# A change to a kernel

A Trainium2 kernel in raw Bass for eight cores. Each change is traced through the code before it is run; then its result is given, and at the end why.

## The inputs

From the reference program:

~~~python
kernel_name = 'mk_prb_d1_jaxref_1024_ee5abd'
def setup_inputs(seed: int = 0):
    np.random.seed(seed)
    _w = jnp.asarray
    def _L0_attn_setup():
        import jax, jax.numpy as jnp
        import numpy as np
        E = 1024
        H = 16
        D = E // H
        K = 17
        SCALE = D ** (-0.5)
        MAX_DIST = float(K // 2)
        MASK_PENALTY = 10000.0
        def _ln(x, g, b, eps=1e-05):
            mu = jnp.mean(x, axis=-1, keepdims=True)
            var = jnp.mean(jnp.square(x - mu), axis=-1, keepdims=True)
            return (x - mu) * jax.lax.rsqrt(var + eps) * g + b
        key = jax.random.key(seed)
        ks = jax.random.split(key, 6)
        def s(k, shape, std):
            return jax.random.normal(k, shape, jnp.float32) * std
        return {'x': jax.random.normal(ks[0], (4, 2048, E), jnp.float32), 'Wq': s(ks[1], (E, E), E ** (-0.5)), 'Wkv': s(ks[2], (E, 2 * E), E ** (-0.5)), 'q_g': jnp.ones((D,), jnp.float32), 'q_b': jnp.zeros((D,), jnp.float32), 'k_g': jnp.ones((D,), jnp.float32), 'k_b': jnp.zeros((D,), jnp.float32), 'Wwin': s(ks[3], (E, 2 * H), 0.1 * E ** (-0.5)), 'bwin': jnp.zeros((2 * H,), jnp.float32), 'Wout': s(ks[4], (E, E), E ** (-0.5))}
    _L0_attn_in = _L0_attn_setup()
    def _L0_ffn_setup():
        import jax, jax.numpy as jnp
        import numpy as np
        MANT_BITS = 8
        _PWL_X = jnp.linspace(-4.0, 4.0, 33, dtype=jnp.float32)
        _PWL_Y = 0.5 * _PWL_X * (1.0 + jax.lax.erf(_PWL_X / jnp.sqrt(jnp.float32(2.0))))
        def float2fix(x, mantissa_bits):
            s = jnp.float32(2.0 ** mantissa_bits)
            q = jnp.round(x * s) / s
            return x + jax.lax.stop_gradient(q - x)
        def pwlin_gelu_basic(x, mantissa_bits_in, mantissa_bits_out):
            xq = float2fix(x, mantissa_bits_in)
            y = jnp.interp(xq, _PWL_X, _PWL_Y)
            y = jnp.where(xq > 4.0, xq, jnp.where(xq < -4.0, jnp.float32(0.0), y))
            return float2fix(y, mantissa_bits_out)
        key = jax.random.key(seed)
        k_x, k_w1, k_b1, k_w2, k_b2 = jax.random.split(key, 5)
        dim, ff_dim = (1024, 4096)
        B, S = (32, 512)
        sc1 = 1.0 / np.sqrt(dim)
        sc2 = 1.0 / np.sqrt(ff_dim)
        return {'x': jax.random.normal(k_x, (B, S, dim), dtype=jnp.float32), 'w1': jax.random.uniform(k_w1, (dim, ff_dim), jnp.float32, -sc1, sc1), 'b1': jax.random.uniform(k_b1, (ff_dim,), jnp.float32, -sc1, sc1), 'w2': jax.random.uniform(k_w2, (ff_dim, dim), jnp.float32, -sc2, sc2), 'b2': jax.random.uniform(k_b2, (dim,), jnp.float32, -sc2, sc2)}
    _L0_ffn_in = _L0_ffn_setup()
    _d = {
        "L0_attn_x": _L0_attn_in["x"],
        "L0_attn_Wq": _L0_attn_in["Wq"],
        "L0_attn_Wkv": _L0_attn_in["Wkv"],
        "L0_attn_q_g": _L0_attn_in["q_g"],
        "L0_attn_q_b": _L0_attn_in["q_b"],
        "L0_attn_k_g": _L0_attn_in["k_g"],
        "L0_attn_k_b": _L0_attn_in["k_b"],
        "L0_attn_Wwin": _L0_attn_in["Wwin"],
        "L0_attn_bwin": _L0_attn_in["bwin"],
        "L0_attn_Wout": _L0_attn_in["Wout"],
        "L0_ffn_w1": _L0_ffn_in["w1"],
        "L0_ffn_b1": _L0_ffn_in["b1"],
        "L0_ffn_w2": _L0_ffn_in["w2"],
        "L0_ffn_b2": _L0_ffn_in["b2"],
    }
    _x0 = _d["L0_attn_x"]
    _d["L0_attn_x"] = jax.random.normal(jax.random.fold_in(jax.random.key(seed), 1), (4, 4096, 1024), dtype=_x0.dtype)
    del _x0
    return _d
~~~

## The kernel

This version passes the check below. Parts that the changes do not touch are left out, as marked.

~~~python
import numpy as np
import ml_dtypes
from contextlib import ExitStack
import concourse.bass as bass
import concourse.mybir as mybir
from concourse.bass_utils import run_bass_kernel_spmd
F32 = mybir.dt.float32
BF16 = mybir.dt.bfloat16
I32 = mybir.dt.int32
I16 = mybir.dt.int16
AF = mybir.ActivationFunctionType
ALU = mybir.AluOpType
AX = mybir.AxisListType
B, L, E = 4, 4096, 1024
H, D = 16, 64
F = 4096
T = 2048
NT = 16
EC = 8
FC = 32
SEC = 512
WK = 48
# ... lines 23 to 27 left out
        self.sem, self.n = sem, 0
    def step(self, ins):
        ins.then_inc(self.sem, 1)
        self.n += 1
    def join(self, eng):
        eng.wait_ge(self.sem, self.n)
def build_nc():
# ... lines 35 to 54 left out
    v_s = nc.dram_tensor("v_s", [T + 16, E], BF16, kind="Internal").ap()
# ... lines 56 to 60 left out
    with ctx:
        def psalloc(name, shape, dt):
            return ctx.enter_context(nc.psum_tensor(name, shape, dt))
        def sem(name):
            return ctx.enter_context(nc.semaphore(name))
        def at(name, off, shape, dt):
            return nc.alloc_sbuf_tensor_at(name, shape, dt, offset=SB0 + off)
        XN, OT, QT, W1A, W1B, WORK, CONST = 0, 32768, 65536, 98304, 131072, 164096, 210176
        xnT = at("xnT", XN, [128, EC * T], BF16)
# ... lines 70 to 72 left out
        wq = at("wq", OT, [128, EC * E], BF16)
        wk = at("wk", OT + 16384, [128, EC * E], BF16)
        wv = at("wv", W1A, [128, EC * E], BF16)
        width = at("width", CONST, [128, NT * H], F32)
        nshp = at("nshp", CONST + 1024, [128, NT * H], F32)
        cI = at("cI", CONST + 2048, [128, 128], BF16)
        cR = at("cR", CONST + 2304, [128, WK], BF16)
# ... lines 80 to 82 left out
        PA = psalloc("PA", [128, 2048], F32)
        PT = psalloc("PT", [128, 2048], BF16)
        PB = psalloc("PB", [128, 1024], F32)
# ... lines 86 to 89 left out
        s_w = [sem("s_wq"), sem("s_wk"), sem("s_wv")]
# ... lines 91 to 94 left out
        g_raw = sem("g_raw")
        a_raw = sem("a_raw")
# ... lines 97 to 102 stand in the diff
        p_mm = sem("p_mm")
# ... lines 104 to 113 stand in the diff
        w_th = sem("w_th")
        c_vld = [sem("c_vld%d" % i) for i in range(3)]
        c_pad = sem("c_pad")
        c_arg = sem("c_arg")
        c_tanh = sem("c_tanh")
        c_sc = sem("c_sc")
        c_lg = sem("c_lg")
# ... lines 121 to 126 left out
        c_o = sem("c_o")
# ... lines 128 to 153 left out
        vraw, graw, araw = Raw(v_raw), Raw(g_raw), Raw(a_raw)
        NCONST = 8
        LO = W1A + 16384
        xr = [at("xr%d" % i, LO + 4096 * i, [128, E], F32) for i in range(3)]
        xn = [at("xn%d" % i, LO + 12288 + 2048 * i, [128, E], BF16) for i in range(2)]
# ... lines 159 to 165 stand in the diff
        bmean = [at("bmean%d" % i, SM + 512 + 128 * i, [128, 32], F32) for i in range(2)]
        bm2 = [at("bm2%d" % i, SM + 768 + 128 * i, [128, 32], F32) for i in range(2)]
        bvar = [at("bvar%d" % i, SM + 1024 + 128 * i, [128, 32], F32) for i in range(2)]
        bsd = [at("bsd%d" % i, SM + 1280 + 128 * i, [128, 32], F32) for i in range(2)]
        brs = [at("brs%d" % i, SM + 1536 + 128 * i, [128, 32], F32) for i in range(2)]
# ... lines 171 to 177 stand in the diff
        mskt = at("mskt", SM + 3200, [128, 16], F32)
        cep = at("cep", SM + 3264, [128, 1], F32)
        qgs = at("qgs", SM + 3296, [128, 1], F32)
        qbs = at("qbs", SM + 3328, [128, 1], F32)
# ... lines 182 to 222 stand in the diff
        def tslot(e):
            return PT[:, (e % 2) * 1024:(e % 2 + 1) * 1024]
        def heads(t, np_):
            return t[0:np_, :].rearrange("p (h d) -> p h d", d=D)
        with nc.Block(no_gpsimd_drain=True) as blk:
            @blk.sync
            def _(sync):
                def x_load(t):
                    if t >= 3:
                        sync.wait_ge(x_n, t - 2)
                    if t < NT:
# ... lines 234 to 255 stand in the diff
                             in_=Wq.rearrange("(kc p) j -> p kc j", p=128)).then_inc(s_w[0], 16)
                gp.dma_start(out=wk[:].rearrange("p (kc j) -> p kc j", j=E),
                             in_=Wkv.rearrange("(kc p) j -> p kc j", p=128)[:, :, 0:E]).then_inc(s_w[1], 16)
                gp.dma_start(out=wv[:].rearrange("p (kc j) -> p kc j", j=E),
                             in_=Wkv.rearrange("(kc p) j -> p kc j", p=128)[:, :, E:2 * E]).then_inc(s_w[2], 16)
                gp.dma_start(out=wwinb[:].rearrange("p (kc j) -> p kc j", j=2 * H),
                             in_=Wwin.rearrange("(kc p) j -> p kc j", p=128)).then_inc(s_wwin, 16)
                gp.memset(cg0[:], -48.0)
                gp.memset(cg1[:], -47.75)
# ... lines 265 to 273 stand in the diff
                    if b >= 1:
                        gp.dma_start(out=w2b[(b - 1) * 256:b * 256, :], in_=w2[(b - 1) * 256:b * 256, :]
                                     ).then_inc(s_w2b, 16)
            @blk.vector
            def _(v):
                def x_stats(t):
# ... lines 280 to 315 stand in the diff
                    v.scalar_tensor_tensor(bvar[b % 2][0:np_, 0:w], bssq[b % 2][0:np_, 0:w], 1.0 / D, m2,
                                           ALU.mult, ALU.subtract).then_inc(p_var, 1)
                def scale(b):
                    np_, w = (128, 32) if b < 16 else (16, 16)
                    v.wait_ge(p_sd, b + 1)
                    vraw.step(v.reciprocal(brs[b % 2][0:np_, 0:w], bsd[b % 2][0:np_, 0:w]))
                    vraw.join(v)
                    for k, u in enumerate(pair_units(b)):
# ... lines 324 to 367 stand in the diff
                v.tensor_tensor(kT[:].rearrange("p (kc t) -> p kc t", t=T + 16)[:, :, T + 8:T + 16],
                                htmp[:].rearrange("p (kc r) -> p kc r", r=16)[:, :, 8:16],
                                mskt[:, 8:16].unsqueeze(1).broadcast_to([128, EC, 8]), ALU.mult)
            @blk.scalar
            def _(a):
                def x_dev(t):
# ... lines 374 to 382 stand in the diff
                    if t < NT:
                        a.activation(xnT[:].rearrange("p (kc t) -> p kc t", t=T)[:, :, t * 128:(t + 1) * 128],
                                     tslot(e).rearrange("p (kc t) -> p kc t", t=128), AF.Copy).then_inc(t_cp, 1)
# ... lines 386 to 392 stand in the diff
                        a.activation(htmp[:], tslot(e)[:, 0:128], AF.Identity, bias=kbs[:], scale=kgs[:]
                                     ).then_inc(t_cp, 1)
                    elif p == 0:
                        a.activation(qT[:, t * E:(t + 1) * E], tslot(e), AF.Identity, bias=qbs[:], scale=qgs[:]
                                     ).then_inc(t_cp, 1)
                    else:
                        a.activation(kT[:].rearrange("p (kc t) -> p kc t", t=T + 16)[:, :, 8 + t * 128:136 + t * 128],
                                     tslot(e).rearrange("p (kc t) -> p kc t", t=128), AF.Identity, bias=kbs[:],
                                     scale=kgs[:]).then_inc(t_cp, 1)
                a.dma_start(out=cI[:], in_=ident).then_inc(s_id, 16)
                for dst, src in ((cR, Rmc), (qgs, qg2), (qbs, qb2), (kgs, kg2), (kbs, kb2),
                                 (b1s, b1c), (mskt, mskin), (bwb, bwin1)):
                    a.dma_start(out=dst[:], in_=src).then_inc(s_const, 16)
# ... lines 406 to 455 stand in the diff
                    if e >= 2:
                        pe.wait_ge(t_cp, e - 1)
                    for kc in range(EC):
                        if np_ == 128:
                            ins = pe.transpose(tslot(e)[:, kc * 128:(kc + 1) * 128], src[:, kc * 128:(kc + 1) * 128], cI[:])
                        else:
                            ins = pe.transpose(tslot(e)[:, kc * 16:(kc + 1) * 16],
                                               src[0:16, kc * 128:(kc + 1) * 128], cI[0:16, 0:16])
                    ins.then_inc(t_tr, 1)
                def x_transposes(t):
                    pe.wait_ge(x_n, t + 1)
                    transposes(ev_x[t], xn[t % 2], rows_of(t))
# ... lines 468 to 485 stand in the diff
                                ins = pe.matmul(slot(i)[0:m, s * 512:(s + 1) * 512], lhs,
# ... lines 487 to 550 stand in the diff
                                     in_=Wout.rearrange("(kc p) j -> p kc j", p=128)[:, :, 0:512]
# ... lines 552 to 557 stand in the diff
                    if n < NT:
                        v.wait_ge(c_sc, n + 1)
# ... lines 560 to 567 stand in the diff
                        vraw.step(v.reduce_sum(sme[m % 2][:], hj(lg[m % 3]), AX.X))
                    if n < NT:
                        v.wait_ge(c_lg, n + 1)
# ... lines 571 to 574 left out
                    if n < NT:
                        vraw.join(v)
                        v.tensor_tensor(hj(lg[n % 3]), hj(lg[n % 3]), over_j(nmx[n % 2][:]), ALU.add).then_inc(c_sh, 1)
                    if m >= 0:
# ... lines 579 to 581 left out
                        v.tensor_tensor(
                            pn[m % 2][:].rearrange("p (c a j) -> p a c j", a=2, j=64)[:, :, :, 0:WK],
# ... lines 584 to 595 stand in the diff
                        a.activation(lg[n % 3][:], lg[n % 3][:], AF.Exp).then_inc(c_exp, 1)
                    n = it - 2
                    if 0 <= n < NT:
# ... lines 599 to 601 left out
                        a.activation(pt[n % 2][:], ptr(n), AF.Copy).then_inc(c_pt, 1)
                    n = it - 3
# ... lines 604 to 628 stand in the diff
                        if n >= 2:
                            pe.wait_ge(c_pt, n - 1)
                        for c in range(8):
                            ins = pe.transpose(ptr(n)[:, c * 128:(c + 1) * 128], pn[n % 2][:, c * 128:(c + 1) * 128],
                                               cI[:])
                        ins.then_inc(c_ptr, 1)
                    n = it - 3
                    if 0 <= n < NT:
                        pe.wait_ge(c_pt, n + 1)
                        pe.wait_ge(c_vld[n % 3], 32 * (n // 3 + 1))
                        if n >= 1:
                            pe.wait_ge(c_o, n)
                        for ci in range(8):
                            for sub in range(4):
                                for par in range(2):
# ... lines 644 to 646 left out
                                    ins = pe.matmul(PB[p0:p0 + 64, q0:q0 + 32], vw[n % 3][p0:p0 + WK, v0:v0 + 64],
# ... lines 648 to 678 left out
        def ps1(g):
            return PB[:, (g % 2) * 512:(g % 2 + 1) * 512]
# ... lines 681 to 684 left out
        with nc.Block() as blk:
            @blk.sync
            def _(sync):
                def x_load(u):
                    if u >= 2:
                        sync.wait_ge(f_rst[u % 2], 16 * (u // 2))
                    sync.dma_start(out=xe[u % 2][:], in_=xm[rows(u % 16), (u // 16) * 512:(u // 16 + 1) * 512]
                                   ).then_inc(f_xld[u % 2], 16)
# ... lines 693 to 760 left out
            def _(pe):
                for s in range(NSEC + 1):
                    for i in range(FC):
                        if s < NSEC:
                            g = FC * s + i
                            if s == 0 and i % 4 == 0:
                                pe.wait_ge(f_w1ld[i // 4], 16)
# ... lines 768 to 774 stand in the diff
                            if i % 16 == 0:
                                pe.wait_ge(s_wo[i // 16], 16)
                            if i >= 2:
                                pe.wait_ge(f_silu, i - 1)
                            wo, tt = (woA, woB)[i // 16], i % 16
                            for kc in range(EC):
                                ins = pe.matmul(pso(i), oT[:, kc * T + tt * 128:kc * T + (tt + 1) * 128],
                                                wo[:, kc * 512:(kc + 1) * 512], start=(kc == 0), stop=(kc == EC - 1))
                            ins.then_inc(f_womm, 1)
# ... lines 784 to 793 left out
                        def step(r, fc, cc):
                            return pe.matmul(ps2(r), hid[(s - 1) % 2][:, (31 - fc) * 512 + r * 128:(31 - fc) * 512 + (r + 1) * 128],
                                             w2_of(cc)[:, (fc % 2) * 512:(fc % 2 + 1) * 512],
                                             start=(fc == 0), stop=(fc == FC - 1))
# ... lines 798 to 878 left out
            def _(a):
                a.wait_ge(f_b1, 1)
                for st in range(NG + 3):
# ... lines 882 to 899 left out
                    if g < NG:
# ... lines 901 to 904 left out
                        a.activation(ghi[g % 3][:], ix[g % 3][:], AF.Gelu, bias=cg1[:], scale=1.0 / 256.0).then_inc(f_act, 1)
                    if 1 <= st <= 32:
# ... lines 907 to 910 left out
                        a.activation(att[u % 4][:], pso(u), AF.Tanh).then_inc(f_silu_t, 1)
# ... lines 912 to 915 left out
            @blk.gpsimd
# ... lines 917 to 923 stand in the diff
                    if 2 <= st < 34:
                        u = st - 2
                        gp.wait_ge(f_silu, u + 1)
                        gp.wait_ge(f_xld[u % 2], 16 * (u // 2 + 1))
                        gp.tensor_tensor(xe[u % 2][:], att[u % 4][:], xe[u % 2][:], ALU.add).then_inc(f_r, 1)
                    gp.wait_ge(f_act, g + 1)
                    gp.tensor_tensor(ghi[g % 3][:], ghi[g % 3][:], glo[g % 3][:], ALU.subtract).then_inc(f_dg, 1)
    return nc
def kernel(L0_attn_x, L0_attn_Wq, L0_attn_Wkv, L0_attn_q_g, L0_attn_q_b,
           L0_attn_k_g, L0_attn_k_b, L0_attn_Wwin, L0_attn_bwin, L0_attn_Wout,
# ... lines 934 to 940 stand in the diff
    w2v = np.ascontiguousarray(np.asarray(L0_ffn_w2, dtype=np.float32))
    qg = np.asarray(L0_attn_q_g, np.float32)
# ... lines 943 to 985 left out
~~~

## The check

Each version is built for the chip and then run in the instruction-level simulator with its race detector on. The run must end, and the outputs must be finite and agree with the reference within bounds. A version can fail by a data race, a semaphore race, a deadlock, NaN or inf, wrong values, a read of memory that it has not written, or a refusal by the build. The simulator fills memory that was never written with NaN and refuses most reads of bytes that still belong to an earlier tile.

## Change 1, to the kernel above

~~~diff
--- before.py
+++ after.py
@@ -97,6 +97,7 @@
         x_ld = [sem("x_ld%d" % i) for i in range(3)]
         x_mv = sem("x_mv")
         x_sd = sem("x_sd")
+        x_bc = sem("x_bc")
         x_n = sem("x_n")
         t_tr = sem("t_tr")
         t_cp = sem("t_cp")
@@ -104,10 +105,15 @@
         p_silu = sem("p_silu")
         p_sq = sem("p_sq")
         p_ssq = sem("p_ssq")
+        p_mean = sem("p_mean")
         p_var = sem("p_var")
         p_sd = sem("p_sd")
         p_c = sem("p_c")
         p_n = sem("p_n")
+        v_mm = sem("v_mm")
+        v_th = sem("v_th")
+        v_out = sem("v_out")
+        v_halo = sem("v_halo")
         v_st = [sem("v_st0"), sem("v_st1")]
         w_mm = sem("w_mm")
         w_in = sem("w_in")
@@ -159,7 +165,7 @@
         sv = [at("sv%d" % i, WORK + 4096 * i, [128, E], F32) for i in range(4)]
         sq = [at("sq%d" % i, WORK + 16384 + 4096 * i, [128, E], F32) for i in range(2)]
         nb = [at("nb%d" % i, WORK + 24576 + 2048 * i, [128, E], BF16) for i in range(4)]
-        vst = [at("vst%d" % i, WORK + 32768 + 2048 * i, [128, E], BF16) for i in range(2)]
+        wtmp = at("wtmp", WORK + 32768, [128, E], F32)
         SM = WORK + 36864
         bsum = [at("bsum%d" % i, SM + 128 * i, [128, 32], F32) for i in range(2)]
         bssq = [at("bssq%d" % i, SM + 256 + 128 * i, [128, 32], F32) for i in range(2)]
@@ -171,7 +177,8 @@
         xst = [at("xst%d" % i, SM + 1792 + 64 * i, [128, 16], F32) for i in range(2)]
         xsd = [at("xsd%d" % i, SM + 1920 + 32 * i, [128, 1], F32) for i in range(2)]
         xrs = [at("xrs%d" % i, SM + 1984 + 32 * i, [128, 1], F32) for i in range(2)]
-        xnhf = at("xnhf", SM + 2048, [128, EC * 16], BF16)
+        xnb = [at("xnb%d" % i, SM + 2048 + 32 * i, [128, 1], F32) for i in range(2)]
+        xnhf = at("xnhf", WORK + 44544, [128, EC * 16], BF16)
         htmp = at("htmp", SM + 2304, [128, 128], BF16)
         wwinb = at("wwinb", SM + 2560, [128, EC * 2 * H], BF16)
         bwb = at("bwb", SM + 3072, [128, 2 * H], F32)
@@ -182,41 +189,31 @@
         kgs = at("kgs", SM + 3360, [128, 1], F32)
         kbs = at("kbs", SM + 3392, [128, 1], F32)
         cex = at("cex", SM + 3424, [128, 1], F32)
-        wtmp = sq[1]
-        NU = 50
-        def unit(i):
-            if i < 12:
-                return i // 4, i % 4
-            if i < 48:
-                return i % 3, i // 3
-            return i - 47, 16
-        def pair_end(b):
-            return 2 * b + 1 if b < 4 else (3 * b + 1 if b < 16 else 48)
-        ends = {pair_end(b): b for b in range(17)}
-        ln_of = {}
-        for i in range(NU):
-            if unit(i)[0] < 2:
-                ln_of[i] = len(ln_of)
+        units = [(0, t) for t in range(4)] + [(1, t) for t in range(4)]
+        units += [(p, t) for t in range(4, 15) for p in range(2)]
+        units += [(2, 0), (0, 15), (1, 15), (1, 16)]
+        NU = len(units)
+        UW = units.index((2, 0))
+        lns = [i for i in range(NU) if i != UW]
+        ln_of = {i: l for l, i in enumerate(lns)}
+        ends = {lns[min(2 * b + 1, 32)]: b for b in range(17)}
         def pair_units(b):
-            e = pair_end(b)
-            return [e] if b == 16 else [e - 1, e]
+            return lns[2 * b:2 * b + 2]
         def rows_of(t):
             return 128 if t < NT else 16
-        def due(i):
-            if i - 4 in ends:
-                return pair_units(ends[i - 4])[0]
-            if i - 5 in ends and ends[i - 5] < 16:
-                return pair_units(ends[i - 5])[1]
-            return None
+        due = {i: [] for i in range(NU + 6)}
+        for e, b in ends.items():
+            for k, u in enumerate(pair_units(b)):
+                due[e + 4 + k].append(u)
         ev_x = {t: t for t in range(4)}
         ev_n = {}
         n_ev = 4
-        for i in range(NU + 5):
-            if i % 3 == 1 and 4 <= (i + 2) // 3 <= 16:
-                ev_x[(i + 2) // 3] = n_ev
+        for i in range(NU + 6):
+            if i % 2 == 0 and 4 <= (i + 2) // 2 <= 16:
+                ev_x[(i + 2) // 2] = n_ev
                 n_ev += 1
-            if due(i) is not None:
-                ev_n[due(i)] = n_ev
+            for u in due[i]:
+                ev_n[u] = n_ev
                 n_ev += 1
         def slot(i):
             return (PA[:, 0:1024], PA[:, 1024:2048], PB[:, 0:1024])[i % 3]
@@ -234,22 +231,8 @@
                         sync.dma_start(out=xr[t % 3][:], in_=xm[t * 128:(t + 1) * 128, :]).then_inc(x_ld[t % 3], 16)
                     else:
                         sync.dma_start(out=xr[t % 3][0:16, :], in_=xh).then_inc(x_ld[t % 3], 16)
-                for t in range(7):
+                for t in range(17):
                     x_load(t)
-                for i in range(NU):
-                    p, t = unit(i)
-                    if i % 3 == 0 and 4 <= i // 3 + 1 <= 13:
-                        x_load(i // 3 + 4)
-                    if p == 2:
-                        vs = vst[t % 2]
-                        sync.wait_ge(p_silu, i + 1)
-                        if t < NT:
-                            sync.dma_start(out=v_s[8 + t * 128:8 + (t + 1) * 128, :], in_=vs[:]).then_inc(v_st[t % 2], 16)
-                        else:
-                            sync.dma_start(out=v_s[0:8, :], in_=vs[0:8, :]).then_inc(v_st[t % 2], 16)
-                            sync.dma_start(out=v_s[T + 8:T + 16, :], in_=vs[8:16, :]).then_inc(v_st[t % 2], 16)
-                sync.wait_ge(v_st[0], 16 * 10)
-                sync.wait_ge(v_st[1], 16 * 8)
             @blk.gpsimd
             def _(gp):
                 gp.dma_start(out=wq[:].rearrange("p (kc j) -> p kc j", j=E),
@@ -265,9 +248,9 @@
                 gp.memset(cex[:], 1e-5 / 65536.0)
                 gp.memset(cep[:], 1e-5).then_inc(s_set, 1)
                 for b in range(17):
-                    gp.wait_ge(p_var, b + 1)
+                    gp.wait_ge(p_mean, b + 1)
                     for k, u in enumerate(pair_units(b)):
-                        np_ = rows_of(unit(u)[1])
+                        np_ = rows_of(units[u][1])
                         s = heads(sv[ln_of[u] % 4], np_)
                         m = bmean[b % 2][0:np_, 16 * k:16 * k + 16]
                         gp.tensor_tensor(s, s, m.unsqueeze(2).broadcast_to([np_, H, D]), ALU.subtract).then_inc(p_c, 1)
@@ -280,36 +263,41 @@
                     np_ = rows_of(t)
                     xt, st = xr[t % 3][0:np_, :], xst[t % 2][0:np_, :]
                     v.wait_ge(x_ld[t % 3], 16 * (t // 3 + 1))
+                    if t >= 2:
+                        v.wait_ge(x_bc, t - 1)
                     v.bn_stats(st[:, 0:6], xt[:, 0:512])
                     vraw.step(v.bn_stats(st[:, 6:12], xt[:, 512:1024]))
                     vraw.join(v)
                     v.bn_aggr(st[:, 12:14], st[:, 0:12]).then_inc(x_mv, 1)
-                def x_norm(t):
+                def x_scale(t):
                     np_ = rows_of(t)
                     v.wait_ge(x_sd, t + 1)
+                    if t >= 2:
+                        v.wait_ge(x_n, t - 1)
                     vraw.step(v.reciprocal(xrs[t % 2][0:np_, :], xsd[t % 2][0:np_, :]))
-                    if t >= 2:
-                        v.wait_ge(t_tr, ev_x[t - 2] + 1)
                     vraw.join(v)
-                    v.tensor_scalar(xn[t % 2][0:np_, :], xr[t % 3][0:np_, :], xst[t % 2][0:np_, 12:13],
-                                    xrs[t % 2][0:np_, :], ALU.subtract, ALU.mult).then_inc(x_n, 1)
+                    v.scalar_tensor_tensor(xnb[t % 2][0:np_, :], xst[t % 2][0:np_, 12:13], -1.0, xrs[t % 2][0:np_, :],
+                                           ALU.mult, ALU.mult).then_inc(x_bc, 1)
                 def sums(i):
                     l = ln_of[i]
                     b = l // 2
-                    np_ = rows_of(unit(i)[1])
+                    np_ = rows_of(units[i][1])
                     k = 16 * (l % 2)
-                    v.wait_ge(p_silu, i + 1)
+                    v.wait_ge(p_silu, l + 1)
                     vraw.step(v.reduce_sum(bsum[b % 2][0:np_, k:k + 16], heads(sv[l % 4], np_), AX.X))
+                    if i in ends:
+                        w = k + 16
+                        if b >= 2:
+                            v.wait_ge(p_c, 2 * b - 2)
+                        vraw.join(v)
+                        v.tensor_scalar(bmean[b % 2][0:np_, 0:w], bsum[b % 2][0:np_, 0:w], 1.0 / D, None, ALU.mult
+                                        ).then_inc(p_mean, 1)
                     v.wait_ge(p_sq, l + 1)
                     v.reduce_sum(bssq[b % 2][0:np_, k:k + 16], heads(sq[l % 2], np_), AX.X).then_inc(p_ssq, 1)
                 def variance(b):
                     np_, w = (128, 32) if b < 16 else (16, 16)
                     me, m2 = bmean[b % 2][0:np_, 0:w], bm2[b % 2][0:np_, 0:w]
-                    if b >= 2:
-                        v.wait_ge(p_c, 2 * b - 2)
-                    vraw.join(v)
-                    vraw.step(v.tensor_scalar(me, bsum[b % 2][0:np_, 0:w], 1.0 / D, None, ALU.mult))
-                    vraw.join(v)
+                    v.wait_ge(p_mean, b + 1)
                     vraw.step(v.tensor_tensor(m2, me, me, ALU.mult))
                     vraw.join(v)
                     v.wait_ge(p_ssq, min(2 * b + 2, 33))
@@ -324,44 +312,46 @@
                         l = ln_of[u]
                         v.wait_ge(p_c, l + 1)
                         if l >= 4:
-                            v.wait_ge(t_tr, ev_n[pair_units((l - 4) // 2)[l % 2]] + 1)
+                            v.wait_ge(t_tr, ev_n[lns[l - 4]] + 1)
                         r = brs[b % 2][0:np_, 16 * k:16 * k + 16].unsqueeze(2).broadcast_to([np_, H, D])
                         v.tensor_tensor(heads(nb[l % 4], np_), heads(sv[l % 4], np_), r, ALU.mult).then_inc(p_n, 1)
                 x_stats(0)
                 x_stats(1)
-                x_norm(0)
+                x_scale(0)
+                x_scale(1)
                 x_stats(2)
-                x_norm(1)
                 x_stats(3)
-                x_norm(2)
-                x_norm(3)
+                x_scale(2)
+                x_scale(3)
                 v.wait_ge(s_const, 16 * NCONST)
                 v.tensor_scalar(qgs[:], qgs[:], 0.125, None, ALU.mult)
                 v.tensor_scalar(qbs[:], qbs[:], 0.125, None, ALU.mult)
                 v.tensor_scalar(b1s[:], b1s[:], 256.0, 12288.0, ALU.mult, ALU.add).then_inc(s_set, 1)
+                th = wtmp[:, 512:1024].rearrange("p (t w c a) -> p w t c a", t=NT, w=2, a=2)
                 for i in range(NU + 2):
-                    if i % 3 == 0 and 4 <= i // 3 + 1 <= 16:
-                        x_norm(i // 3 + 1)
+                    if i % 2 == 0 and 4 <= (i + 6) // 2 <= 16:
+                        x_stats((i + 6) // 2)
                     if i - 2 in ends:
                         scale(ends[i - 2])
-                    if i % 3 == 2 and 4 <= (i + 4) // 3 <= 16:
-                        x_stats((i + 4) // 3)
+                    if i == UW + 1:
+                        v.wait_ge(p_mm, UW + 1)
+                        v.scalar_tensor_tensor(wtmp[:, 0:512].rearrange("p (t w) -> p t w", w=2 * H),
+                                               slot(UW)[:, 0:512].rearrange("p (t w) -> p t w", w=2 * H), 1.0 / 256.0,
+                                               bwb[:].unsqueeze(1).broadcast_to([128, NT, 2 * H]), ALU.mult, ALU.add
+                                               ).then_inc(w_in, 1)
                     if i in ln_of:
                         sums(i)
                     if i in ends:
                         variance(ends[i])
-                v.wait_ge(w_mm, 1)
-                v.scalar_tensor_tensor(wtmp[:, 0:512].rearrange("p (t w) -> p t w", w=2 * H),
-                                       PB[:, 0:512].rearrange("p (t w) -> p t w", w=2 * H), 1.0 / 256.0,
-                                       bwb[:].unsqueeze(1).broadcast_to([128, NT, 2 * H]), ALU.mult, ALU.add
-                                       ).then_inc(w_in, 1)
-                th = wtmp[:, 512:1024].rearrange("p (t w c a) -> p w t c a", t=NT, w=2, a=2)
-                v.wait_ge(w_th, 1)
-                v.tensor_scalar(width[:].rearrange("p (t a c) -> p t c a", t=NT, a=2), th[:, 0], 4.0, 4.5,
-                                ALU.mult, ALU.add)
-                v.tensor_scalar(nshp[:].rearrange("p (t a c) -> p t c a", t=NT, a=2), th[:, 1], -2.375, -2.625,
-                                ALU.mult, ALU.add)
-                v.wait_ge(t_cp, ev_n[48] + 1)
+                    if i % 2 == 0 and 4 <= (i + 4) // 2 <= 16:
+                        x_scale((i + 4) // 2)
+                    if i == UW + 2:
+                        v.wait_ge(w_th, 1)
+                        v.tensor_scalar(width[:].rearrange("p (t a c) -> p t c a", t=NT, a=2), th[:, 0], 4.0, 4.5,
+                                        ALU.mult, ALU.add)
+                        v.tensor_scalar(nshp[:].rearrange("p (t a c) -> p t c a", t=NT, a=2), th[:, 1], -2.375, -2.625,
+                                        ALU.mult, ALU.add)
+                v.wait_ge(t_cp, ev_n[NU - 1] + 1)
                 v.tensor_tensor(kT[:].rearrange("p (kc t) -> p kc t", t=T + 16)[:, :, 0:8],
                                 htmp[:].rearrange("p (kc r) -> p kc r", r=16)[:, :, 0:8],
                                 mskt[:, 0:8].unsqueeze(1).broadcast_to([128, EC, 8]), ALU.mult)
@@ -374,9 +364,16 @@
                     np_ = rows_of(t)
                     a.wait_ge(x_mv, t + 1)
                     if t >= 2:
-                        a.wait_ge(x_n, t - 1)
+                        a.wait_ge(x_bc, t - 1)
                     a.activation(xsd[t % 2][0:np_, :], xst[t % 2][0:np_, 13:14], AF.Sqrt, bias=cex[0:np_, :],
                                  scale=1.0 / 65536.0).then_inc(x_sd, 1)
+                def x_norm(t):
+                    np_ = rows_of(t)
+                    a.wait_ge(x_bc, t + 1)
+                    if t >= 2:
+                        a.wait_ge(t_tr, ev_x[t - 2] + 1)
+                    a.activation(xn[t % 2][0:np_, :], xr[t % 3][0:np_, :], AF.Identity, bias=xnb[t % 2][0:np_, :],
+                                 scale=xrs[t % 2][0:np_, :]).then_inc(x_n, 1)
                 def x_out(t):
                     e = ev_x[t]
                     a.wait_ge(t_tr, e + 1)
@@ -386,7 +383,7 @@
                     else:
                         a.activation(xnhf[:], tslot(e)[:, 0:128], AF.Copy).then_inc(t_cp, 1)
                 def n_out(u):
-                    p, t = unit(u)
+                    p, t = units[u]
                     e = ev_n[u]
                     a.wait_ge(t_tr, e + 1)
                     if t == NT:
@@ -406,50 +403,50 @@
                 a.wait_ge(s_set, 1)
                 x_dev(0)
                 x_dev(1)
+                x_norm(0)
+                x_norm(1)
+                x_dev(2)
+                x_dev(3)
                 x_out(0)
-                x_dev(2)
                 x_out(1)
-                x_dev(3)
+                x_norm(2)
+                x_norm(3)
                 x_out(2)
                 x_out(3)
                 a.wait_ge(s_set, 2)
-                for i in range(NU + 5):
-                    if i < NU:
-                        p, t = unit(i)
-                        np_ = rows_of(t)
+                for i in range(NU + 6):
+                    if i % 2 == 1 and 4 <= (i + 3) // 2 <= 16:
+                        x_norm((i + 3) // 2)
+                    if i % 2 == 0 and 4 <= (i + 2) // 2 <= 16:
+                        x_out((i + 2) // 2)
+                    if i in ln_of:
+                        l = ln_of[i]
+                        np_ = rows_of(units[i][1])
                         a.wait_ge(p_mm, i + 1)
-                        if p < 2:
-                            l = ln_of[i]
-                            if l >= 4:
-                                a.wait_ge(p_n, l - 3)
-                            a.activation(sv[l % 4][0:np_, :], slot(i)[0:np_, :], AF.Silu, scale=1.0 / 256.0).then_inc(p_silu, 1)
-                            if l >= 2:
-                                a.wait_ge(p_ssq, l - 1)
-                            a.wait_ge(p_silu, i + 1)
-                            a.activation(sq[l % 2][0:np_, :], sv[l % 4][0:np_, :], AF.Square).then_inc(p_sq, 1)
-                        else:
-                            if t >= 2:
-                                a.wait_ge(v_st[t % 2], 16 * (t // 2))
-                            a.activation(vst[t % 2][0:np_, :].rearrange("p (a c d) -> p c a d", a=2, d=D),
-                                         slot(i)[0:np_, :].rearrange("p (c a d) -> p c a d", a=2, d=D),
-                                         AF.Silu, scale=1.0 / 256.0).then_inc(p_silu, 1)
-                    if i == NU:
+                        if l >= 4:
+                            a.wait_ge(p_n, l - 3)
+                        a.activation(sv[l % 4][0:np_, :], slot(i)[0:np_, :], AF.Silu, scale=1.0 / 256.0).then_inc(p_silu, 1)
+                        if l >= 2:
+                            a.wait_ge(p_ssq, l - 1)
+                        a.wait_ge(p_silu, l + 1)
+                        a.activation(sq[l % 2][0:np_, :], sv[l % 4][0:np_, :], AF.Square).then_inc(p_sq, 1)
+                    if i == UW + 1:
                         a.wait_ge(w_in, 1)
                         araw.step(a.activation(wtmp[:, 0:512], wtmp[:, 0:512], AF.Silu))
                         araw.join(a)
                         a.activation(wtmp[:, 512:1024], wtmp[:, 0:512], AF.Tanh, scale=0.5).then_inc(w_th, 1)
+                    for u in due[i]:
+                        n_out(u)
                     if i - 1 in ends:
                         b = ends[i - 1]
                         np_, w = (128, 32) if b < 16 else (16, 16)
                         a.wait_ge(p_var, b + 1)
+                        if b >= 2:
+                            a.wait_ge(p_n, 2 * b - 2)
                         a.activation(bsd[b % 2][0:np_, 0:w], bvar[b % 2][0:np_, 0:w], AF.Sqrt, bias=cep[0:np_, :],
                                      scale=1.0).then_inc(p_sd, 1)
-                    if i % 3 == 2 and 4 <= (i + 4) // 3 <= 16:
-                        x_dev((i + 4) // 3)
-                    if i % 3 == 1 and 4 <= (i + 2) // 3 <= 16:
-                        x_out((i + 2) // 3)
-                    if due(i) is not None:
-                        n_out(due(i))
+                    if i % 2 == 0 and 4 <= (i + 4) // 2 <= 16:
+                        x_dev((i + 4) // 2)
             @blk.tensor
             def _(pe):
                 def transposes(e, src, np_):
@@ -468,18 +465,21 @@
                 pe.wait_ge(s_id, 16)
                 for t in range(4):
                     x_transposes(t)
-                for i in range(NU + 5):
-                    if i % 3 == 1 and 4 <= (i + 2) // 3 <= 16:
-                        x_transposes((i + 2) // 3)
-                    if i < NU:
-                        p, t = unit(i)
-                        w = (wq, wk, wv)[p]
+                for i in range(NU + 6):
+                    if i % 2 == 0 and 4 <= (i + 2) // 2 <= 16:
+                        x_transposes((i + 2) // 2)
+                    if i < NU and i >= 3:
+                        if i - 3 == UW:
+                            pe.wait_ge(w_in, 1)
+                        else:
+                            pe.wait_ge(p_silu, ln_of[i - 3] + 1)
+                    if i in ln_of:
+                        p, t = units[i]
+                        w = (wq, wk)[p]
                         m = rows_of(t)
-                        if i in (0, 4, 8):
+                        if i in (0, 4):
                             pe.wait_ge(s_w[p], 16)
                         pe.wait_ge(t_cp, ev_x[t] + 1)
-                        if i >= 3:
-                            pe.wait_ge(p_silu, i - 2)
                         for kc in range(EC):
                             lhs = xnT[:, kc * T + t * 128:kc * T + (t + 1) * 128] if t < NT else xnhf[:, kc * 16:(kc + 1) * 16]
                             for s in range(2):
@@ -487,64 +487,85 @@
                                                 w[:, kc * E + s * 512:kc * E + (s + 1) * 512],
                                                 start=(kc == 0), stop=(kc == EC - 1))
                         ins.then_inc(p_mm, 1)
-                    if i == NU:
+                    if i == UW:
                         pe.wait_ge(s_wwin, 16)
-                        pe.wait_ge(p_silu, 48)
+                        pe.wait_ge(t_cp, ev_x[15] + 1)
                         for tt in range(NT):
                             for kc in range(EC):
-                                ins = pe.matmul(PB[:, tt * 32:(tt + 1) * 32], xnT[:, kc * T + tt * 128:kc * T + (tt + 1) * 128],
+                                ins = pe.matmul(slot(i)[:, tt * 32:(tt + 1) * 32], xnT[:, kc * T + tt * 128:kc * T + (tt + 1) * 128],
                                                 wwinb[:, kc * 32:(kc + 1) * 32], start=(kc == 0), stop=(kc == EC - 1))
-                        ins.then_inc(w_mm, 1)
-                    if due(i) is not None:
-                        u = due(i)
+                        ins.then_inc(p_mm, 1)
+                    for u in due[i]:
                         pe.wait_ge(p_n, ln_of[u] + 1)
-                        transposes(ev_n[u], nb[ln_of[u] % 4], rows_of(unit(u)[1]))
+                        transposes(ev_n[u], nb[ln_of[u] % 4], rows_of(units[u][1]))
         w1t = at("w1t", W1A, [128, EC * F], BF16)
         woA = at("woA", QT, [128, EC * 512], BF16)
+        W1POS = (2, 3, 0, 1, 4, 5, 6, 7)
         def w1_load(gp, q):
-            gp.dma_start(out=w1t[:, q * 4096:(q + 1) * 4096].rearrange("p (kc f) -> p kc f", f=512),
+            gp.dma_start(out=w1t[:, W1POS[q] * 4096:(W1POS[q] + 1) * 4096].rearrange("p (kc f) -> p kc f", f=512),
                          in_=w1.rearrange("(kc p) f -> p kc f", p=128)[:, :, q * 512:(q + 1) * 512]
                          ).then_inc(f_w1ld[q], 16)
         vw = [at("vw%d" % i, WORK + 4096 * i, [128, 2048], BF16) for i in range(3)]
-        dm = [at("dm%d" % i, WORK + 12288 + 3072 * i, [128, 768], F32) for i in range(3)]
-        lg = [at("lg%d" % i, WORK + 21504 + 3072 * i, [128, 768], F32) for i in range(3)]
-        pn = [at("pn%d" % i, WORK + 30720 + 2048 * i, [128, 1024], BF16) for i in range(2)]
-        pt = [at("pt%d" % i, WORK + 34816 + 2048 * i, [128, 1024], BF16) for i in range(2)]
-        nmx = [at("nmx%d" % i, WORK + 38912 + 64 * i, [128, H], F32) for i in range(2)]
-        sme = [at("sme%d" % i, WORK + 39040 + 64 * i, [128, H], F32) for i in range(2)]
-        rsm = [at("rsm%d" % i, WORK + 39168 + 64 * i, [128, H], F32) for i in range(2)]
+        dm = [at("dm%d" % i, WORK + 12288 + 3072 * i, [128, 768], F32) for i in range(2)]
+        lg = [at("lg%d" % i, WORK + 18432 + 3072 * i, [128, 768], F32) for i in range(3)]
+        pn = [at("pn%d" % i, WORK + 27648 + 2048 * i, [128, 1024], BF16) for i in range(2)]
+        pt = [at("pt%d" % i, WORK + 31744 + 2048 * i, [128, 1024], BF16) for i in range(2)]
+        nmx = [at("nmx%d" % i, WORK + 35840 + 64 * i, [128, H], F32) for i in range(2)]
+        sme = [at("sme%d" % i, WORK + 35968 + 64 * i, [128, H], F32) for i in range(2)]
+        rsm = [at("rsm%d" % i, WORK + 36096 + 64 * i, [128, H], F32) for i in range(2)]
+        vst = [at("vst%d" % i, WORK + 36224 + 2048 * i, [128, E], BF16) for i in range(2)]
+        vth = at("vth", WORK + 40320, [128, E], F32)
+        pv = PA[:, 1024:2048]
+        scores = PA[:, 0:1024]
         def hj(t):
             return t[:].rearrange("p (h j) -> p h j", j=WK)
         def over_j(t):
             return t.unsqueeze(2).broadcast_to([128, H, WK])
-        def scores(n):
-            return PA[:, (n % 2) * 1024:(n % 2 + 1) * 1024]
         def ptr(n):
             return PT[:, (n % 2) * 1024:(n % 2 + 1) * 1024]
         with nc.Block() as blk:
             @blk.sync
             def _(sync):
-                for n in range(NT):
+                def v_stored(x):
+                    if x == 0:
+                        sync.wait_ge(v_halo, 32)
+                    else:
+                        sync.wait_ge(v_st[x % 2], 16 * ((x + 1) // 2))
+                def v_load(n):
                     if n >= 3:
                         sync.wait_ge(c_av, n - 2)
                     for a in range(2):
                         sync.dma_start(out=vw[n % 3][64 * a:64 * a + WK, :].rearrange("p (s d) -> p s d", s=4),
                                        in_=bass.AP(v_s.tensor, n * 128 * E + a * 512, [[E, WK], [32 * E, 4], [1, 512]])
                                        ).then_inc(c_vld[n % 3], 16)
+                for x in range(NT + 1):
+                    sync.wait_ge(v_out, x + 1)
+                    if x == 0:
+                        sync.dma_start(out=v_s[0:8, :], in_=vst[0][0:8, :]).then_inc(v_halo, 16)
+                        sync.dma_start(out=v_s[T + 8:T + 16, :], in_=vst[0][8:16, :]).then_inc(v_halo, 16)
+                    else:
+                        sync.dma_start(out=v_s[8 + (x - 1) * 128:8 + x * 128, :], in_=vst[x % 2][:]).then_inc(v_st[x % 2], 16)
+                    if x == 2:
+                        v_stored(0)
+                        v_stored(1)
+                    if x >= 2:
+                        v_stored(x)
+                        v_load(x - 2)
+                v_load(NT - 1)
             @blk.gpsimd
             def _(gp):
                 for i in range(2):
                     gp.memset(pn[i][:], 0.0).then_inc(c_pad, 1)
                 for n in range(NT):
-                    if n >= 3:
-                        gp.wait_ge(c_lg, n - 2)
+                    if n >= 2:
+                        gp.wait_ge(c_lg, n - 1)
                     hs = slice(n * H, (n + 1) * H)
-                    graw.step(gp.tensor_tensor(hj(dm[n % 3]), cR[:].unsqueeze(1).broadcast_to([128, H, WK]),
+                    graw.step(gp.tensor_tensor(hj(dm[n % 2]), cR[:].unsqueeze(1).broadcast_to([128, H, WK]),
                                                over_j(width[:, hs]), ALU.subtract))
                     graw.join(gp)
-                    gp.tensor_tensor(hj(dm[n % 3]), hj(dm[n % 3]), over_j(nshp[:, hs]), ALU.mult).then_inc(c_arg, 1)
-                    if n in (1, 3, 5, 7):
-                        w1_load(gp, n // 2)
+                    gp.tensor_tensor(hj(dm[n % 2]), hj(dm[n % 2]), over_j(nshp[:, hs]), ALU.mult).then_inc(c_arg, 1)
+                    if n in (2, 5):
+                        w1_load(gp, n // 3)
                     if n == 8:
                         gp.wait_ge(c_sc, 4)
                         gp.dma_start(out=woA[:].rearrange("p (kc j) -> p kc j", j=512),
@@ -552,6 +573,17 @@
                                      ).then_inc(s_wo[0], 16)
             @blk.vector
             def _(v):
+                def v_silu(x):
+                    np_ = 128 if x else 16
+                    v.wait_ge(v_th, x + 1)
+                    if x == 2:
+                        v.wait_ge(v_halo, 32)
+                    elif x > 2:
+                        v.wait_ge(v_st[x % 2], 16 * ((x - 1) // 2))
+                    v.scalar_tensor_tensor(vst[x % 2][0:np_, :], vth[0:np_, :], 1.0, pv[0:np_, :],
+                                           ALU.add, ALU.mult).then_inc(v_out, 1)
+                for x in range(3):
+                    v_silu(x)
                 v.wait_ge(c_pad, 2)
                 for it in range(NT + 1):
                     n, m = it, it - 1
@@ -560,8 +592,8 @@
                         v.wait_ge(c_tanh, n + 1)
                         if n >= 3:
                             v.wait_ge(c_pn, n - 2)
-                        v.scalar_tensor_tensor(hj(lg[n % 3]), hj(dm[n % 3]), 5e3,
-                                               scores(n).rearrange("p (h j) -> p h j", j=64)[:, :, 0:WK],
+                        v.scalar_tensor_tensor(hj(lg[n % 3]), hj(dm[n % 2]), 5e3,
+                                               scores.rearrange("p (h j) -> p h j", j=64)[:, :, 0:WK],
                                                ALU.mult, ALU.add).then_inc(c_lg, 1)
                     if m >= 0:
                         v.wait_ge(c_exp, m + 1)
@@ -584,12 +616,24 @@
                             lg[m % 3][:].rearrange("p (a c j) -> p a c j", a=2, j=WK),
                             rsm[m % 2][:].rearrange("p (a c) -> p a c", a=2).unsqueeze(3).broadcast_to([128, 2, 8, WK]),
                             ALU.mult).then_inc(c_pn, 1)
+                    if it + 3 <= NT:
+                        v_silu(it + 3)
             @blk.scalar
             def _(a):
+                def v_tanh(x):
+                    np_ = 128 if x else 16
+                    a.wait_ge(v_mm, x + 1)
+                    if x >= 1:
+                        a.wait_ge(v_out, x)
+                    a.activation(vth[0:np_, :], pv[0:np_, :], AF.Tanh, scale=1.0 / 512.0).then_inc(v_th, 1)
+                for x in range(3):
+                    v_tanh(x)
                 for it in range(NT + 3):
                     if it < NT:
                         a.wait_ge(c_arg, it + 1)
-                        a.activation(dm[it % 3][:], dm[it % 3][:], AF.Tanh).then_inc(c_tanh, 1)
+                        a.activation(dm[it % 2][:], dm[it % 2][:], AF.Tanh).then_inc(c_tanh, 1)
+                    if it + 3 <= NT:
+                        v_tanh(it + 3)
                     n = it - 1
                     if 0 <= n < NT:
                         a.wait_ge(c_sh, n + 1)
@@ -604,25 +648,41 @@
                     if 0 <= n < NT:
                         a.wait_ge(c_av, n + 1)
                         a.activation(oT[:].rearrange("p (kc t) -> p kc t", t=T)[:, :, n * 128:(n + 1) * 128],
-                                     PB[:, 0:1024].rearrange("p (kc t) -> p kc t", t=128), AF.Copy, scale=0.5).then_inc(c_o, 1)
+                                     PB[:, 0:1024].rearrange("p (kc t) -> p kc t", t=128), AF.Copy, scale=0.5 / 512.0).then_inc(c_o, 1)
             @blk.tensor
             def _(pe):
+                def v_unit(x):
+                    m = 128 if x else 16
+                    if x >= 1:
+                        pe.wait_ge(v_out, x)
+                    for kc in range(EC):
+                        lhs = xnT[:, kc * T + (x - 1) * 128:kc * T + x * 128] if x else xnhf[:, kc * 16:(kc + 1) * 16]
+                        for s in range(2):
+                            ins = pe.matmul(pv[0:m, s * 512:(s + 1) * 512], lhs,
+                                            wv[:, kc * E + s * 512:kc * E + (s + 1) * 512],
+                                            start=(kc == 0), stop=(kc == EC - 1))
+                    ins.then_inc(v_mm, 1)
+                pe.wait_ge(s_w[2], 16)
+                for x in range(3):
+                    v_unit(x)
                 for it in range(NT + 3):
                     n = it
                     if n < NT:
-                        if n >= 2:
-                            pe.wait_ge(c_lg, n - 1)
+                        if n >= 1:
+                            pe.wait_ge(c_lg, n)
                         for c in range(8):
                             for sub in range(4):
                                 for par in range(2):
                                     q0 = n * E + c * 128 + 32 * sub
                                     k0 = c * (T + 16) + n * 128 + 32 * sub
                                     p0 = 64 * par
-                                    ins = pe.matmul(scores(n)[32 * sub:32 * sub + 32,
+                                    ins = pe.matmul(scores[32 * sub:32 * sub + 32,
                                                               par * 512 + c * 64:par * 512 + c * 64 + WK],
                                                     qT[p0:p0 + 64, q0:q0 + 32], kT[p0:p0 + 64, k0:k0 + WK],
                                                     start=True, stop=True)
                         ins.then_inc(c_sc, 1)
+                    if it + 3 <= NT:
+                        v_unit(it + 3)
                     n = it - 2
                     if 0 <= n < NT:
                         pe.wait_ge(c_pn, n + 1)
@@ -768,7 +828,7 @@
                             if g >= 2:
                                 pe.wait_ge(f_hm, g - 1)
                             for kc in range(EC):
-                                ins = pe.matmul(ps1(g), w1t[:, (i // 4) * 4096 + kc * 512 + (i % 4) * 128:(i // 4) * 4096 + kc * 512 + (i % 4 + 1) * 128],
+                                ins = pe.matmul(ps1(g), w1t[:, W1POS[i // 4] * 4096 + kc * 512 + (i % 4) * 128:W1POS[i // 4] * 4096 + kc * 512 + (i % 4 + 1) * 128],
                                                 xnT[:, kc * T + s * SEC:kc * T + (s + 1) * SEC], start=(kc == 0), stop=(kc == EC - 1))
                             ins.then_inc(f_w1mm, 1)
                         if s == 0:
@@ -917,7 +977,7 @@
             def _(gp):
                 gp.dma_start(out=woB[:].rearrange("p (kc j) -> p kc j", j=512),
                              in_=Wout.rearrange("(kc p) j -> p kc j", p=128)[:, :, 512:1024]).then_inc(s_wo[1], 16)
-                for q in range(4, 8):
+                for q in range(2, 8):
                     w1_load(gp, q)
                 for st in range(NG):
                     g = st
@@ -934,7 +994,8 @@
            L0_ffn_w1, L0_ffn_b1, L0_ffn_w2, L0_ffn_b2):
     x = np.ascontiguousarray(np.asarray(L0_attn_x, dtype=np.float32))
     Wqv = np.ascontiguousarray(np.asarray(L0_attn_Wq, dtype=np.float32))
-    Wkvv = np.ascontiguousarray(np.asarray(L0_attn_Wkv, dtype=np.float32))
+    Wkvv = np.array(L0_attn_Wkv, dtype=np.float32)
+    Wkvv[:, E:] = Wkvv[:, E:].reshape(E, H // 2, 2, D).transpose(0, 2, 1, 3).reshape(E, E)
     Wwinv = np.ascontiguousarray(np.asarray(L0_attn_Wwin, dtype=np.float32))
     Woutv = np.ascontiguousarray(np.asarray(L0_attn_Wout, dtype=np.float32))
     w1v = np.ascontiguousarray(np.asarray(L0_ffn_w1, dtype=np.float32))
~~~

### Trace

1. The diff, hunk by hunk.
 - Semaphores: adds x_bc, p_mean, v_mm, v_th, v_out, v_halo.
 - SBUF: `wtmp` moves to WORK+32768, 4096 B; `xnb` at SM+2048; `xnhf` moves to WORK+44544, 256 B.
 - Schedule: `units` has 34 entries, Q and K only, plus the window unit UW; `due` becomes a list; ev_x and ev_n are renumbered.
 - First block: sync keeps only x loads; gpsimd centres on p_mean; x_norm moves to scalar; vector gets x_scale and an early mean, and does the window work inside its loop; tensor waits by unit.
 - Second block: w1 positions are permuted; dm drops to two buffers; scores use PA[:, 0:1024] alone; V is computed in PA[:, 1024:2048] with tanh, stored to v_s and reloaded as vw; the oT scale becomes 0.5/512.
 - Third block: W1POS in the matmul, w1_load for q 2..7. Host: Wkv's V columns are permuted.

2. Unit indices. Entries 0–7 are Q 0–3 and K 0–3. Entries 8–29 are t=4..14 for both p, so (0,t) sits at 2t. Then UW=30, (0,15)=31, (1,15)=32, (1,16)=33; NU=34. lns has 33 entries: 0..29, 31, 32, 33. For b=15, lns[31]=32; for b=16, lns[32]=33; ends are 1,3,...,29,32,33. due: e=29 gives 33, 34; e=32 gives 36, 37; e=33 gives 37. Index 37 holds u=32 (from b=15) and u=33 (from b=16), in dict order. Range NU+6=40 covers all. ev_n[33] is last, so `ev_n[NU - 1]` is the final transpose.

3. Does x_out precede use? x_out(t) runs at i=2t-2, and unit (0,t) at i=2t. UW needs x 15, done at i=28. t=16 is done at i=30, and unit 33 needs it. That closes.

4. x chain slots: xr is 3 deep, reloaded after `x_n, t-2`, which scalar now increments after reading xr. x_stats(t) reads x_ld. Preamble on vector: stats 0, 1, scale 0, 1, stats 2 (waits x_bc 1), stats 3 (x_ld needs x_n>=1), scale 2 (x_n>=1). Scalar: dev 0, 1, norm 0 (x_bc 1, t_tr none), norm 1, dev 2, dev 3, out 0, out 1, norm 2 (t_tr ev_x[0]+1=1). Tensor: transposes 0, 1, then 2 waits x_n 3 and t_cp 1. All proceed. xnb WAR: x_scale(t) waits x_n t-1, so norm(t-2) has read xnb and xrs. xst WAR: x_stats(t) waits x_bc t-1, so scale t-2 has read 12:13, and xsd(t-2) was read by scalar before that. xsd WAR: x_dev waits x_bc t-1, after the reciprocal by its raw join. The xst column 12 read in x_scale is by vector after bn_aggr; x_sd waits on x_mv, so transitively completed. Good.

5. Loop i for x: x_stats((i+6)/2) at i=2 gives t=4; x_scale((i+4)/2) at i=4 gives t=4; scalar x_dev((i+4)/2) at i=4 gives t=4, x_norm((i+3)/2) at i=5 gives t=4, x_out at i=6. Vector at i=4 runs x_scale(4) late, after sums(4), which needs p_silu 5; scalar issues silu(4) and then x_dev(4) at the end of i=4. Vector x_scale(4) waits x_sd 5. Scalar at the end of i=4 first handles `i - 1 in ends`: 3 is an end, b=1, p_var 2, which vector gave at i=3. Fine. x_norm(4) at i=5: t_tr ev_x[2]+1. Last t=16: stats i=26, scale/dev i=28, norm i=29, transposes i=30. Good.

6. Tensor slot reuse: unit i uses slot i%3 and waits for unit i-3's silu. i=33: i-3=30=UW waits w_in. Between i=31 and 33 vector at i=31 does the w_in write after p_mm 31. p_mm counts units including UW in order, and scalar waits p_mm i+1. Good. UW writes slot(30)=PA[:,0:512], after p_silu ln_of[27]+1.

7. Could scalar and vector deadlock round UW? Scalar at i=31: silu(31) on p_mm 32, then w_in. Vector at i=31: scale(29) first, from i-2=29: p_sd 15, which scalar issues at i=30. Then w_in, sums(31). At scalar i=31: silu, Square with p_ssq l-1 where l=30 needs 29. Fine. p_n for l=30 needs 27, meaning b=13 scaled (end 27) at vector i=29. Good. At vector i=32: sums(32), variance(15), then w_th. Scalar at i=31 has issued w_th. Fine.

8. b=15 and 16 ends at 32 and 33: sums(33) with l=32; p_n >= 29 for silu: b=14's end 29 is scaled at i=31. silu(32) l=31 needs p_n 28, b=13. Good. bsd guard at b: p_n 2b-2, b=16 wants 30, i.e. b=14 scaled. Vector scale(b) reads bsd after p_sd. variance(16) at i=33 writes bvar[0], last read by bsd of 14 before p_sd 15; scale(14) waited that. bm2 is vector only. bssq[b%2] and bsum are written by vector; sums(33) of b=16 overwrites bssq[0] of b=14, whose variance was read by vector earlier; is that reader complete? scale(14) waited p_sd, which follows p_var. Good. For b in the middle, e.g. b=2 sums(4) writes bsum[0] read by b=0's mean; variance(0) waited p_mean. bssq of b=0 read by variance at i=1; sums(4) comes after scale(0) at i=3 waited p_sd. Good. bmean WAR: p_c 2b-2 waits gpsimd; the m2 reader is joined.

9. sv order: scalar's Square reads sv while gpsimd centres sv in place on p_mean, without p_var. Formerly p_var implied p_ssq and hence both Squares. Does p_mean imply Square is done? p_mean(b) needs p_silu for the two units and the reduce_sums. gpsimd then issues

   `gp.tensor_tensor(s, s, m..., ALU.subtract)`

   on sv[ln%4] of both units. For the first unit of the pair, vector's sums waited p_sq, so its Square is done. For the second unit, `v.wait_ge(p_sq, l + 1)` comes after p_mean. Square of that unit reads sv and may still run when gpsimd subtracts. A gpsimd wait on p_sq might stand in left-out lines, but this loop runs in the diff: `gp.wait_ge(p_mean, b + 1)`, then for k, the subtract. The lines between, up to old 265–273, are contiguous, so no p_sq wait exists.

10. Is that ordering supplied some other way? gpsimd does the first unit's subtract, then the second's. The Square waits p_silu l+1 and is issued right behind Silu; vector needs reduce_sum plus a join plus the mean, then gpsimd subtracts unit one first. In time the Square very likely ends first, but no semaphore orders the Square's read against gpsimd's write. For b=16 there is a single unit, so the subtract follows even sooner. A detector based on happens-before flags it; the other chains (x_bc, p_n) that gpsimd sees do not carry it, as gpsimd waits only on p_mean.

11. The remaining places. WORK+44544: SM+3424+32 = WORK+40320, so `xnhf` is clear, and ends at 44800 below CONST's 46080. vth spans 40320–44416, clear of xnhf. vst 36224–40320 is good. Score reuse waits c_lg n; pv reuse waits v_out x. The vth WAR is covered by v_out. wv at W1A stays unoverwritten: W1POS 0,1 land on slots 2,3, the upper 16 KiB from LO. V halving: tanh(x/512) with (1+tanh)·x gives 512·silu; the 0.5/512 scale is consistent.

12. Forecast. Data flow, slots and waits otherwise close. The gpsimd centring of the second unit in each pair against scalar's Square has no ordering wait, on every pair, beginning at unit 1. A data race is the expected first failure.

Verdict before the run: it fails with a data race (chance of passing: 8 in 100).

### Result

The version failed with a data race.

~~~text
RaceCondition: Single-core race (core 0)
WRITE(sv1_63) without proper synchronization with prior op READ(sv1_63) which is Activation instruction #25, but this WRITE is only synchronized with Activation instructions through #24.
Prior Instruction I-873 : ACT Activation out=[dt.float32@sq1_67_set:[[1024, 128], [1, 1024]]] in=[dt.float32@sv1_63_set:[[1024, 128], [1, 1024]], 0, 1, 0] func=ActivationFunctionType.Square  update:S[p_sq]++1
Current Instruction I-152 :  PL TensorTensor out=[dt.float32@sv1_63_set:[[1024, 128], [1, 1024]]] in=[dt.float32@sv1_63_set:[[1024, 128], [1, 1024]], dt.float32@bmean0_77_set+16:[[32, 128], [1, 16], [0, 64]]] op=AluOpType.subtract  update:S[p_c]++1
~~~

## Trying a fix

Step 9 found this. I-873 is the `Square` reading `sv1`, Activation #25; I-152 is the Pool `subtract` with `bmean0` at +16, the pair's second unit, ordered only through #24. Each subtract needs its own unit's `p_sq` count, while the early `p_mean` stays.

~~~diff
--- before.py
+++ after.py
@@ -254,4 +254,5 @@
                         s = heads(sv[ln_of[u] % 4], np_)
                         m = bmean[b % 2][0:np_, 16 * k:16 * k + 16]
+                        gp.wait_ge(p_sq, ln_of[u] + 1)
                         gp.tensor_tensor(s, s, m.unsqueeze(2).broadcast_to([np_, H, D]), ALU.subtract).then_inc(p_c, 1)
                     if b >= 1:
~~~

Scalar raises `p_sq` once per entry of `lns`, in order, so `ln_of[u] + 1` counts exactly the unit's Square, up to 33 for the lone last unit. The Square needs only earlier `p_ssq` counts, which do not need its own subtract, so no cycle forms. No space is used. The remaining risk is a fault that this race hid, in the PSUM hand-offs or the V stores of the second block; the traced waits there appear to close. Chance of passing: 84 in 100.

The patched version passed the check.

The run confirms that the wait removes the reported race and that no other fault was hidden within the check; the patched version was not run on a chip. The patch cures the fault. The cause's "Each subtract needs its own unit's `p_sq` count" is too wide: in a full pair the first unit was already ordered through vector's wait before the mean. "The Square needs only earlier `p_ssq` counts" leaves out waits: Square also waits for its own unit's `p_silu`, and that Silu waits for `p_mm` and for `p_n` at `l - 3`, which is raised by earlier units in `lns`. None of these needs the unit's own subtract, so there is still no cycle. The patch gives up overlap of Square with the same unit's subtract, and the early mean stays.

## Why change 1 failed

The rule is in the Trainium skill's architecture page: engines run in parallel and synchronise only through semaphores. Before the change Pool waited `p_var`, which followed `p_ssq` and so both Squares of the pair. For the pair's last unit `p_mean` follows only `p_silu`, which Silu raises and Square does not. On a chip Square could read partly centred values and spoil the variance; this was not run.

The trace in hindsight. The forecast was right, and step 9 decided it. Step 4 has a slip without effect: it says "xsd(t-2) was read by scalar before that". Scalar writes `xsd`; vector's `reciprocal` reads it. What scalar reads is column 13 of `xst`. Step 7's "scale(29)" is only a label by the ending unit: the code calls `scale(ends[29])`, that is pair 14, and the `p_sd` 15 it gives is right. Step 10's "very likely ends first" is a guess on timing that no run shows. Step 3's "unit (0,t) at i=2t" holds for t=4..14 but not for t=15, as step 2 lists (0,15) at 31; that is later still, so the step's conclusion stands. The patched version, which adds only that one wait, passed the check in the simulator.

To carry over. When a writer is moved from a late semaphore to an earlier one, list every earlier read and write of its buffer that the late one implied and check that the earlier one still covers each, separately for the last member of a pair.
